# A change to a kernel

A Trainium2 kernel in Tile for eight cores. Each change is traced through the code before it is run; then its result is given, and at the end why.

## The inputs

From the reference program:

~~~python
kernel_name = 'mk_adaln_d1_jaxref_r4_0a29e5'
_drawn_inputs = setup_float32
def setup_float32(seed: int=0):
    np.random.seed(seed)
    _w = jnp.asarray
    def _L0_attn_setup():
        import jax, jax.numpy as jnp
        import numpy as np
        B, C, L = (64, 128, 1024)
        key = jax.random.key(0)
        x = jax.random.normal(key, (B, C, L), dtype=jnp.float32)
        return {'x': x}
    _L0_attn_in = _L0_attn_setup()
    def _L0_ffn_setup():
        import jax, jax.numpy as jnp
        import numpy as np
        D_MODEL = 1024
        D_FF = 2752
        key = jax.random.key(0)
        k1, k2, k3, k4 = jax.random.split(key, 4)
        x = jax.random.normal(k1, (2, 512, D_MODEL), dtype=jnp.float32)
        W_gate = jax.random.normal(k2, (D_FF, D_MODEL), dtype=jnp.float32) * D_MODEL ** (-0.5)
        W_up = jax.random.normal(k3, (D_FF, D_MODEL), dtype=jnp.float32) * D_MODEL ** (-0.5)
        W_down = jax.random.normal(k4, (D_MODEL, D_FF), dtype=jnp.float32) * D_FF ** (-0.5)
        return {'x': x, 'W_gate': W_gate, 'W_up': W_up, 'W_down': W_down}
    _L0_ffn_in = _L0_ffn_setup()
    _L0_c = _w((lambda *s: np.random.randn(*s).astype(np.float32) * 0.05)(2, 1024))
    _L0_wmod = _w((lambda *s: np.random.randn(*s).astype(np.float32) * 0.05)(1024, 6 * 1024) * 1024 ** (-0.5))
    _d = {'L0_attn_x': _L0_attn_in['x'], 'L0_ffn_W_gate': _L0_ffn_in['W_gate'], 'L0_ffn_W_up': _L0_ffn_in['W_up'], 'L0_ffn_W_down': _L0_ffn_in['W_down'], 'L0_c': _L0_c, 'L0_wmod': _L0_wmod}
    _x0 = _d['L0_attn_x']
    _d['L0_attn_x'] = jax.random.normal(jax.random.fold_in(jax.random.key(0), 1), (2, 2048, 1024), dtype=_x0.dtype)
    del _x0
    return _d
def setup_float32(seed=0):
    import zlib
    import numpy as np
    out = dict(_drawn_inputs(seed))
    spreads = {}
    factors = {}
    for name, (base, spread) in spreads.items():
        noise = np.random.default_rng([zlib.crc32(name.encode()), seed]).standard_normal(out[name].shape)
        drawn = base * np.exp(spread * noise) if base else spread * noise
        out[name] = jnp.asarray(drawn.astype(out[name].dtype))
    for name, factor in factors.items():
        out[name] = (out[name] * factor).astype(out[name].dtype)
    return out
def setup_inputs():
    return {k: jnp.asarray(v).astype(jnp.bfloat16) for k, v in setup_float32(0).items()}
~~~

## The kernel

This version passes the check below.

~~~python
import numpy as np
import concourse.bass as bass
import concourse.tile as tile
from concourse import mybir
from concourse.masks import make_identity
ALL = ("core_a", "core_b", "hbm")
BF = mybir.dt.bfloat16
F32 = mybir.dt.float32
ACTF = mybir.ActivationFunctionType
ALU = mybir.AluOpType
GROUPS = [list(range(8))]
NB = 8
NJ = 21
LEFT = 64
CHUNKS = [[0, 1, 2, 3, 4], [5, 6, 7, 8, 9], [10, 11, 12, 13, 14], [15, 16, 17, 18, 19, 20, 21]]
WDCH = [list(range(0, 11)), list(range(11, 22))]
def input_shard_spec():
    return {
        "L0_attn_x": (None, ALL, None),
        "L0_ffn_W_gate": (None, ALL),
        "L0_ffn_W_up": (None, ALL),
        "L0_ffn_W_down": (ALL, None),
    }
def kernel(tc, ins, outs):
    nc = tc.nc
    x_d = ins["L0_attn_x"]
    wg_d = ins["L0_ffn_W_gate"]
    wu_d = ins["L0_ffn_W_up"]
    wd_d = ins["L0_ffn_W_down"]
    c_d = ins["L0_c"]
    wm_d = ins["L0_wmod"]
    out = outs[0]
    sel_d = nc.inline_tensor(np.tile(np.eye(4, dtype=np.float32), (8, 1)), name="sel_tab")
    hl_d = nc.inline_tensor(np.kron(np.eye(8), np.tile(np.eye(2), (2, 1))).astype(np.float32), name="hl_tab")
    big = tc.tile_pool(name="big", bufs=1)
    per = tc.tile_pool(name="per", bufs=1)
    wrk = tc.tile_pool(name="wrk", bufs=3)
    with big as big, per as per, wrk as wrk, tc.tile_pool(name="drp", bufs=1, space=bass.MemoryType.DRAM) as drp:
        A0 = 0
        B0 = 45056
        C0 = B0 + 47104
        D0 = C0 + 22528
        E0 = D0 + 8704
        def tl(pool, shape, dt, name, **k):
            return pool.tile(shape, dt, name=name, **k)
        ch_cols = [sum(256 if j < NJ else 128 for j in ch) for ch in CHUNKS]
        ch_off = [A0, A0 + 20480, B0, B0 + 20480]
        V, SC, GP, PE = nc.vector, nc.scalar, nc.gpsimd, nc.tensor
        SC.preload_act_table_set("natural_log_exp_and_others")
        c_sb = tl(per, [16, 128], BF, "c_sb")
        SC.dma_start(c_sb[:], c_d[:, :].rearrange("b (k p) -> (b k) p", p=128))
        sel = tl(per, [32, 4], F32, "sel")
        hl = tl(per, [32, 16], F32, "hl")
        selb = tl(per, [32, 4], BF, "selb")
        SC.dma_start(sel[:], sel_d[:, :])
        SC.dma_start(hl[:], hl_d[:, :])
        pid = nc.sync.partition_id()
        xs = tl(big, [128, 4, 1024], BF, "xs", offset=B0)
        for i in (0, 2, 1, 3):
            nc.sync.dma_start(xs[:, i, :], x_d[i // 2, (i % 2) * 128:(i % 2 + 1) * 128, :])
        wm = [tl(big, [128, 8, 384], BF, f"wm{h}", offset=B0 + 8192 + 6144 * h) for h in range(2)]
        def load_wm(h):
            for u in range(2):
                nc.sync.dma_start(
                    wm[h][:, 4 * u:4 * u + 4, :],
                    wm_d[512 * u:512 * (u + 1), bass.ds(pid * 384 + 3072 * h, 384)].rearrange("(k p) c -> p k c", p=128))
        NE = 10
        wgu_e = [tl(big, [128, NE * 128], BF, f"w_e{u}", offset=D0 + 2560 * u) for u in range(2)]
        LT = (NJ - NE) * 128 + 128
        wgu_l = [tl(big, [128, LT], BF, f"w_l{u}", offset=B0 + 20480 + 3072 * u) for u in range(2)]
        wd_sb = tl(big, [128, 2752], BF, "wd_sb", offset=B0 + 28672)
        def load_early(j0, j1):
            for w_sb, w_d in zip(wgu_e, (wg_d, wu_d)):
                v = w_d[0:NJ * 128, :].rearrange("(p j) d -> p j d", j=NJ)
                nc.sync.dma_start(w_sb[:, j0 * 128:j1 * 128].rearrange("p (j d) -> p j d", d=128), v[:, j0:j1, :])
        def load_late():
            for w_sb, w_d in zip(wgu_l, (wg_d, wu_d)):
                v = w_d[0:NJ * 128, :].rearrange("(p j) d -> p j d", j=NJ)
                nc.sync.dma_start(w_sb[:, 0:(NJ - NE) * 128].rearrange("p (j d) -> p j d", d=128), v[:, NE:NJ, :])
                nc.sync.dma_start(w_sb[0:LEFT, (NJ - NE) * 128:], w_d[NJ * 128:2752, :])
            nc.sync.dma_start(wd_sb[:], wd_d[:, :])
        load_wm(0)
        load_early(0, 5)
        load_wm(1)
        load_early(5, NE)
        ident = tl(per, [128, 128], BF, "ident")
        make_identity(nc, ident[:])
        oh = tl(per, [128, 32], BF, "oh")
        V.memset(oh[:], 0.0)
        V.memset(oh[:, 0:1], 1.0)
        ones = tl(per, [128, 128], BF, "ones")
        V.memset(ones[:], 1.0 / 1024.0)
        epst = tl(per, [128, 1], F32, "epst")
        V.memset(epst[:], 1e-5)
        stage = [tl(per, [128, ch_cols[i]], BF, f"stage{i}") for i in range(4)]
        stage_d = [tl(per, [128, 11, 128], BF, f"stage_d{i}") for i in range(2)]
        V.memset(stage_d[1][:, 10, :], 0.0)
        x1T = tl(per, [128, NB, 512], BF, "x1T")
        h2 = tl(per, [128, NB, 512], BF, "h2")
        strow = tl(big, [128, 2, 1536], BF, "strow", offset=B0 + 36864)
        GP.memset(strow[64:128, :, 1024:1536], 0.0)
        K1 = tl(per, [128, 3, 8], F32, "K1")
        K2 = tl(per, [128, 3, 8], F32, "K2")
        K3 = tl(per, [128, 3, 8], F32, "K3")
        K4 = tl(per, [128, 3, 8], F32, "K4")
        GP.memset(K2[:, 2, :], 0.0)
        GP.memset(K3[:, 0, :], 0.0)
        def w_block(u, j):
            if j < NE:
                return wgu_e[u][:, j * 128:(j + 1) * 128]
            if j < NJ:
                return wgu_l[u][:, (j - NE) * 128:(j - NE + 1) * 128]
            return wgu_l[u][0:LEFT, (NJ - NE) * 128:]
        def transpose_chunk(i, alloc, evacs):
            blocks = []
            off = 0
            for j in CHUNKS[i]:
                for u in range(2):
                    n = 128 if j < NJ else LEFT
                    blocks.append((off, n, w_block(u, j), ident[0:n, 0:n]))
                    off += n
            n = 0
            while blocks:
                grp, blocks = blocks[:6], blocks[6:]
                pt = alloc([128, 1024], BF, "ptw")
                o0 = grp[0][0]
                for (o, m, src, idn) in grp:
                    PE.transpose(pt[:, o - o0:o - o0 + m], src, idn)
                e = grp[-1][0] + grp[-1][1]
                evacs[n % len(evacs)](stage[i][:, o0:e], pt[:, 0:e - o0])
                n += 1
        def transpose_wd(i, alloc, evacs):
            js = WDCH[i]
            for n, g in enumerate(range(0, 11, 6)):
                grp = js[g:g + 6]
                pt = alloc([128, 8, 128], BF, "ptd")
                for k, j in enumerate(grp):
                    if j < NJ:
                        src = wd_sb[:, 0:NJ * 128].rearrange("p (q j) -> p j q", j=NJ)[:, j, :]
                        PE.transpose(pt[:, k, :], src, ident[:])
                    else:
                        PE.transpose(pt[0:LEFT, k, :], wd_sb[:, NJ * 128:2752], ident[:])
                full = [j for j in grp if j < NJ]
                evacs[n % len(evacs)](stage_d[i][:, g:g + len(full), :], pt[:, 0:len(full), :])
                if len(full) < len(grp):
                    evacs[n % len(evacs)](stage_d[i][0:LEFT, g + len(full), :], pt[0:LEFT, len(full), :])
        wgu = [None] * 4
        def send_chunk(i):
            wgu[i] = tl(big, [128, 8, ch_cols[i]], BF, f"wgu{i}", offset=ch_off[i])
            with tc.collective(replica_groups=GROUPS, shared_outs=[wgu[i][:]], sems=1, stream=f"w{i % 2}") as cc:
                inc = cc.remote_dma_broadcast_einops(wgu[i][:], stage[i][:], remote_sem=cc.sems[0], repeat="R p f -> S p R f")
                cc.wait_inc(cc.sems[0], inc, acquire=[wgu[i][:]])
        psA = tc.tile_pool(name="psA", bufs=1, space=bass.MemoryType.PSUM)
        ET = mybir.EngineType
        sched = tc.manual_schedule(engines={ET.PE, ET.DVE, ET.Activation})
        sched.__enter__()
        with psA as ps:
            def trt(shape, dt, name):
                return tl(ps, shape, dt, name, tag="tr", bufs=2)
            def rowt(name):
                return tl(ps, [128, 512], F32, name, tag="row", bufs=2)
            def xbt(name):
                return tl(ps, [128, 512], F32, name, tag="xb", bufs=4)
            z = tl(big, [128, 4, 1024], BF, "z", offset=B0 + 20480)
            mv = tl(per, [128, 4, 2], F32, "mv")
            rs = tl(per, [128, 4], F32, "rs")
            junk = tl(big, [128, 1024], BF, "junk", offset=C0 + 20480)
            nm = tl(per, [128, 2], F32, "nm")
            qaa = tl(big, [128, 2, 1024], BF, "qaa", offset=C0)
            qab = tl(big, [128, 2, 1024], BF, "qab", offset=C0 + 4096)
            qbb = tl(big, [128, 2, 1024], BF, "qbb", offset=C0 + 8192)
            st = [tl(per, [128, 2, 6], F32, f"st{i}") for i in range(4)]
            def bn(i, h):
                V.bn_stats(st[i][:, h, :], xs[:, i, 512 * h:512 * (h + 1)])
            def aggr(i):
                V.bn_aggr(mv[:, i, :], st[i][:].rearrange("p a b -> p (a b)"))
            def rstd(i, sc=1.0):
                SC.activation(rs[:, i:i + 1], mv[:, i, 1:2], ACTF.Ln, bias=epst[:], scale=sc)
                SC.activation(rs[:, i:i + 1], rs[:, i:i + 1], ACTF.Exp, scale=-0.5)
            def zap(i):
                V.tensor_scalar(z[:, i, :], xs[:, i, :], mv[:, i, 0:1], rs[:, i:i + 1], op0=ALU.subtract, op1=ALU.mult)
            sp = [xbt("sp0"), xbt("sp1"), xbt("sp2")]
            def tsum(g, t, src):
                for h in range(2):
                    dst = sp[h][32 * g:32 * g + 32, :] if g < 4 else sp[2][32 * h:32 * h + 32, :]
                    PE.matmul(dst, oh[:], src[:, t, 512 * h:512 * (h + 1)], start=(t == 0), stop=(t == 1),
                              tile_position=(0, 32 * (g if g < 4 else h)))
            cT = tl(per, [128, 16], F32, "cT")
            th = tl(per, [128, 16], F32, "th")
            scT = tl(per, [128, 2, 16], BF, "scT")
            ps_c = trt([128, 16], BF, "ps_c")
            PE.transpose(ps_c[:], c_sb[:], ident[0:16, 0:16])
            bn(0, 0)
            bn(0, 1)
            aggr(0)
            SC.activation(junk[:], xs[:, 2, :], ACTF.Copy, accum_out=nm[:, 0:1])
            rstd(0)
            SC.activation(th[:], ps_c[:], ACTF.Exp, scale=-1.0)
            bn(1, 0)
            V.tensor_scalar(nm[:, 1:2], nm[:, 0:1], -1.0 / 1024.0, None, op0=ALU.mult)
            V.tensor_scalar(mv[:, 2, 0:1], nm[:, 0:1], 1.0 / 1024.0, None, op0=ALU.mult)
            SC.activation(junk[:], xs[:, 2, :], ACTF.Square, bias=nm[:, 1:2], accum_out=mv[:, 2, 1:2])
            bn(1, 1)
            aggr(1)
            V.tensor_copy(cT[:], ps_c[:])
            GP.tensor_scalar(th[:], th[:], 1.0, None, op0=ALU.add)
            zap(0)
            V.reciprocal(th[:], th[:])
            GP.tensor_tensor(th[:], th[:], cT[:], op=ALU.mult)
            GP.tensor_copy(scT[:, 0, :], th[:])
            GP.tensor_tensor(scT[:, 1, :], th[:], scT[:, 0, :], op=ALU.subtract)
            rstd(2, 1.0 / 1024.0)
            rstd(1)
            bn(3, 0)
            zap(2)
            GP.tensor_tensor(qbb[:, 0, :], z[:, 2, :], z[:, 2, :], op=ALU.mult)
            bn(3, 1)
            aggr(3)
            zap(1)
            SC.activation(qaa[:, 0, :], z[:, 0, :], ACTF.Square)
            rstd(3)
            SC.activation(qaa[:, 1, :], z[:, 1, :], ACTF.Square)
            V.tensor_tensor(qab[:, 0, :], z[:, 0, :], z[:, 2, :], op=ALU.mult)
            zap(3)
            V.tensor_tensor(qab[:, 1, :], z[:, 1, :], z[:, 3, :], op=ALU.mult)
            SA, CA, GA = range(3)
            scv = scT[:].rearrange("p u (b k) -> p (u b) k", k=8)
            def mod_rows(h):
                pm = rowt(f"pm{h}")
                for k in range(8):
                    PE.matmul(pm[0:4, 0:384], scv[:, :, k], wm[h][:, k, :], start=(k == 0), stop=(k == 7))
                row = tl(per, [4, 384], F32, f"modrow{h}")
                SC.copy(row[:], pm[0:4, 0:384])
                G = tl(per, [32, 384], F32, f"modG{h}")
                with tc.collective(replica_groups=GROUPS, shared_outs=[G[:]], sems=1, stream=f"mod{h}") as cc:
                    inc = cc.remote_dma_broadcast_einops(G[:], row[:], remote_sem=cc.sems[0], repeat="R b f -> S (R b) f")
                    cc.wait_inc(cc.sems[0], inc, acquire=[G[:]])
                return G
            def mod_cols(h, G, alloc):
                pc = alloc(f"pc{h}")[:, 0:48].rearrange("p (j c) -> p j c", j=3)
                for j in range(3):
                    PE.matmul(pc[:, j, :], G[:, j * 128:(j + 1) * 128], hl[:], start=True, stop=True)
                m = tl(per, [128, 2, 3, 8], F32, f"mod{h}")
                for b in range(2):
                    V.tensor_copy(
                        m[:, b].rearrange("p c k -> p (c k)").rearrange("p (r j) -> p r j", j=3),
                        pc.rearrange("p j (r b) -> p b r j", b=2)[:, b])
                return m
            za, zb = z[:, 0:2, :], z[:, 2:4, :]
            warm = trt([128, 512], F32, "warm")
            for _ in range(24):
                PE.matmul(warm[:, 0:128], ident[:], ident[:], start=True, stop=True)
            tsum(3, 0, za)
            tsum(2, 0, zb)
            G0 = mod_rows(0)
            V.tensor_tensor(qbb[:, 1, :], z[:, 3, :], z[:, 3, :], op=ALU.mult)
            tsum(0, 0, qaa)
            tsum(3, 1, za)
            tsum(1, 0, qab)
            tsum(0, 1, qaa)
            tsum(2, 1, zb)
            tsum(1, 1, qab)
            tsum(4, 0, qbb)
            tsum(4, 1, qbb)
            for i, p in enumerate((128, 128, 64)):
                cs = slice(512 * i, 512 * i + 512)
                SC.copy(strow[0:p, 0, cs], sp[i][0:p, :])
                V.tensor_tensor(strow[0:p, 1, cs], sp[i][0:p, :], strow[0:p, 0, cs], op=ALU.subtract)
            stG = tl(big, [32, 2, 1536], BF, "stG", offset=E0)
            with tc.collective(replica_groups=GROUPS, shared_outs=[stG[:]], sems=1, stream="stat") as cc:
                inc = cc.remote_dma_broadcast_einops(
                    stG[:].rearrange("p u f -> p (u f)"), strow[0:128:32].rearrange("p u f -> p (u f)"),
                    remote_sem=cc.sems[0], repeat="R q f -> S (R q) f")
                cc.wait_inc(cc.sems[0], inc, acquire=[stG[:]])
            transpose_chunk(0, trt, [SC.copy, V.tensor_copy])
            send_chunk(0)
            def clamp(eng, dst, src, shape):
                m = tl(wrk, shape, F32, "cl_m", tag="cl_m")
                s = tl(wrk, shape, F32, "cl_s", tag="cl_s")
                eng.scalar_tensor_tensor(m[:], src, -1.0, src, op0=ALU.mult, op1=ALU.max)
                eng.tensor_scalar(m[:], m[:], 0.25, None, op0=ALU.max)
                eng.tensor_scalar(s[:], src, 0.0, 2.0, op0=ALU.is_ge, op1=ALU.mult)
                eng.scalar_tensor_tensor(dst, s[:], -1.0, m[:], op0=ALU.add, op1=ALU.mult)
            NP = 4
            base = tl(big, [128, NB - NP, 512], BF, "base", offset=C0 + 16384)
            dg = tl(big, [128, 2, NB, 128], BF, "dg", offset=B0 + 8192)
            xb = [None] * NB
            def base_x(k):
                xb[k] = xbt(f"xb{k}")
                for i in range(4):
                    PE.matmul(xb[k][:, i * 128:(i + 1) * 128], xs[:, i, k * 128:(k + 1) * 128], ident[:], start=(i == 0), stop=False,
                              skip_group_check=True)
            def base_g(k, copy=True):
                for b in range(2):
                    PE.matmul(xb[k][:, 256 * b:256 * (b + 1)], dg[:, b, k, :], hT[:, k, 256 * b:256 * (b + 1)], start=False,
                              stop=(k >= 6), skip_group_check=True)
                if k >= 6:
                    SC.copy(base[:, k - NP, :], xb[k][:])
            V.tensor_copy(selb[:], sel[:])
            for k in (6, 7):
                base_x(k)
            mod = mod_cols(0, G0, rowt)
            A1 = tl(per, [128, 2, 8], F32, "A1")
            V.tensor_scalar(A1[:], mod[:, :, CA, :], 1.0, None, op0=ALU.add)
            g1 = tl(per, [128, 2, 8], F32, "g1")
            gg = tl(per, [128, 2, 8], F32, "gg")
            clamp(V, g1[:], mod[:, :, GA, :], [128, 2, 8])
            V.tensor_scalar(gg[:], g1[:], 2.0, None, op0=ALU.mult)
            Aa, Ab, sa_, sb_ = A1[:, 0, :], A1[:, 1, :], mod[:, 0, SA, :], mod[:, 1, SA, :]
            GP.tensor_tensor(K1[:, 0, :], Aa, Aa, op=ALU.mult)
            GP.tensor_tensor(K1[:, 1, :], Aa, Ab, op=ALU.mult)
            GP.tensor_tensor(K1[:, 2, :], Ab, Ab, op=ALU.mult)
            GP.tensor_tensor(K2[:, 1, :], Aa, sb_, op=ALU.mult)
            GP.tensor_tensor(K3[:, 1, :], Ab, sa_, op=ALU.mult)
            hT = tl(big, [128, NB, 512], BF, "hT", offset=B0 + 28672)
            Dt = tl(big, [128, NB, 256], BF, "Dt", offset=C0 + 12288)
            def h_blocks(blk, eng, mid=None):
                pt = trt([128, 2, 512], BF, "ptz")
                for u in range(2):
                    for i in range(4):
                        PE.transpose(pt[:, u, i * 128:(i + 1) * 128], z[:, i, (blk + u) * 128:(blk + u + 1) * 128], ident[:])
                for u in range(2):
                    k = blk + u
                    for b in range(2):
                        hs = slice(256 * b, 256 * b + 256)
                        if eng is SC:
                            SC.activation(hT[:, k, hs], pt[:, u, hs], ACTF.Identity,
                                          bias=mod[:, b, SA, k:k + 1], scale=A1[:, b, k:k + 1])
                        else:
                            V.tensor_scalar(hT[:, k, hs], pt[:, u, hs], A1[:, b, k:k + 1], mod[:, b, SA, k:k + 1],
                                            op0=ALU.mult, op1=ALU.add)
                    if u == 0 and mid is not None:
                        mid()
            def dmake(k):
                V.tensor_tensor(Dt[:, k, :], hT[:, k, 256:512], hT[:, k, 0:256], op=ALU.subtract)
            def dgmake(eng, k):
                for b in range(2):
                    eng.tensor_scalar(dg[:, b, k, :], ident[:], gg[:, b, k:k + 1], None, op0=ALU.mult)
            V.scalar_tensor_tensor(K2[:, 0, :], Aa, 2.0, sa_, op0=ALU.mult, op1=ALU.mult)
            V.scalar_tensor_tensor(K3[:, 2, :], Ab, 2.0, sb_, op0=ALU.mult, op1=ALU.mult)
            V.scalar_tensor_tensor(K4[:, 0, :], sa_, 2048.0, sa_, op0=ALU.mult, op1=ALU.mult)
            V.scalar_tensor_tensor(K4[:, 1, :], sa_, 2048.0, sb_, op0=ALU.mult, op1=ALU.mult)
            V.scalar_tensor_tensor(K4[:, 2, :], sb_, 2048.0, sb_, op0=ALU.mult, op1=ALU.mult)
            h_blocks(6, SC)
            h_blocks(0, V)
            G1 = mod_rows(1)
            for k in (0, 1):
                dgmake(GP, k)
            for k in (6, 7):
                GP.tensor_tensor(Dt[:, k, :], hT[:, k, 256:512], hT[:, k, 0:256], op=ALU.subtract)
            for k in (2, 3):
                dgmake(GP, k)
            ps_q = rowt("ps_q")[:, 0:40].rearrange("p (q k) -> p q k", k=8)
            for blk in range(NB):
                for u in range(2):
                    PE.matmul(ps_q[:, 0:4, blk], stG[:, u, blk * 128:(blk + 1) * 128], selb[:], start=(u == 0), stop=(u == 1))
            for v in range(4):
                for u in range(2):
                    PE.matmul(ps_q[:, 4, v:8:4], stG[:, u, 1024 + v * 128:1024 + (v + 1) * 128], selb[:, 0:2], start=(u == 0), stop=(u == 1))
            T = tl(per, [128, 4, 3, 8], F32, "T")
            S3 = tl(per, [128, 3, 8], F32, "S3")
            M = tl(per, [128, 2, 8], F32, "M")
            E = tl(per, [128, 2, 2, 8], F32, "E")
            kap = tl(per, [128, 2, 8], F32, "kap")
            QAA, QAB, ZA_, ZB_, QBB = 0, 1, 3, 2, 4
            for p, q in enumerate((QAA, QAB, QBB)):
                V.tensor_tensor(T[:, 0, p, :], ps_q[:, q, :], K1[:, p, :], op=ALU.mult)
            for t, (q, K) in enumerate(((ZA_, K2), (ZB_, K3))):
                V.tensor_tensor(T[:, 1 + t], K[:], ps_q[:, q:q + 1, :].to_broadcast([128, 3, 8]), op=ALU.mult)
            V.tensor_tensor(T[:, 0], T[:, 0], K4[:], op=ALU.add)
            V.tensor_tensor(T[:, 1], T[:, 1], T[:, 2], op=ALU.add)
            dgmake(V, 6)
            V.tensor_tensor(S3[:], T[:, 0], T[:, 1], op=ALU.add)
            dmake(0)
            V.tensor_tensor(M[:], S3[:, 0:2, :], S3[:, 1:3, :], op=ALU.max)
            dmake(1)
            V.tensor_tensor(E[:, 0], S3[:, 0:2, :], M[:], op=ALU.subtract)
            V.tensor_tensor(E[:, 1], S3[:, 1:3, :], M[:], op=ALU.subtract)
            h_blocks(2, SC, lambda: SC.activation(E[:], E[:], ACTF.Exp, scale=float(2048.0 ** -0.5)))
            for k in (0, 1):
                base_x(k)
                base_g(k)
            base_g(6)
            dgmake(V, 7)
            base_g(7)
            h_blocks(4, SC)
            V.tensor_tensor(M[:], E[:, 0], E[:, 1], op=ALU.add)
            V.reciprocal(M[:], M[:])
            V.tensor_tensor(M[:], M[:], g1[:], op=ALU.mult)
            dgmake(V, 4)
            V.tensor_tensor(kap[:, 0, :], E[:, 1, 0, :], M[:, 0, :], op=ALU.mult)
            V.scalar_tensor_tensor(kap[:, 1, :], E[:, 0, 1, :], -1.0, M[:, 1, :], op0=ALU.mult, op1=ALU.mult)
            dk = tl(big, [128, 2, 6, 128], BF, "dk", offset=C0)
            def kapmm(k):
                for b in range(2):
                    V.tensor_scalar(dk[:, b, k, :], ident[:], kap[:, b, k:k + 1], None, op0=ALU.mult)
                    PE.matmul(xb[k][:, 256 * b:256 * (b + 1)], dk[:, b, k, :], Dt[:, k, :], start=False, stop=True,
                              skip_group_check=True)
                SC.copy(x1T[:, k, :], xb[k][:])
            def stt(k):
                for b in range(2):
                    V.scalar_tensor_tensor(x1T[:, k, 256 * b:256 * (b + 1)], Dt[:, k, :], kap[:, b, k:k + 1],
                                           base[:, k - NP, 256 * b:256 * (b + 1)], op0=ALU.mult, op1=ALU.add)
            sqs = {k: tl(big, [128, 512], BF, f"sq{k}", offset=C0 + 4096 + 1024 * k) for k in range(8)}
            def square(eng, k):
                if eng is SC:
                    SC.activation(sqs[k][:], x1T[:, k, :], ACTF.Square)
                else:
                    eng.tensor_tensor(sqs[k][:], x1T[:, k, :], x1T[:, k, :], op=ALU.mult)
            def base_tr(k):
                xb[k] = trt([128, 512], F32, f"xb{k}")
                for i in range(4):
                    PE.matmul(xb[k][:, i * 128:(i + 1) * 128], xs[:, i, k * 128:(k + 1) * 128], ident[:], start=(i == 0), stop=False,
                              skip_group_check=True)
            ps_m = rowt("ps_m")
            ps_v = rowt("ps_v")
            sumn = [0, 0]
            def sums(w, k):
                PE.matmul((ps_m, ps_v)[w][:], ones[:], (x1T[:, k, :], sqs[k][:])[w], start=(sumn[w] == 0), stop=(sumn[w] == NB - 1))
                sumn[w] += 1
            kapmm(0)
            square(GP, 0)
            kapmm(1)
            square(GP, 1)
            for k in (2, 3):
                base_x(k)
                base_g(k)
            dmake(2)
            kapmm(2)
            dmake(3)
            kapmm(3)
            stt(6)
            dgmake(V, 5)
            for k in (4, 5):
                base_tr(k)
                base_g(k, False)
            dmake(4)
            kapmm(4)
            square(SC, 6)
            dmake(5)
            kapmm(5)
            stt(7)
            square(V, 2)
            square(SC, 7)
            square(V, 3)
            square(V, 4)
            square(V, 5)
            for w, k in ((0, 0), (0, 1), (0, 2), (0, 3), (0, 6), (1, 0), (1, 6), (0, 4), (1, 2), (0, 5), (1, 1), (1, 3), (0, 7),
                         (1, 4), (1, 7), (1, 5)):
                sums(w, k)
            mod2 = mod_cols(1, G1, lambda n: trt([128, 512], F32, n))
            load_late()
            mean = tl(big, [128, 512], BF, "mean", offset=C0 + 20480)
            msq = tl(big, [128, 512], F32, "msq", offset=C0)
            rst = tl(big, [128, 512], BF, "rst", offset=C0 + 21504)
            hf = [slice(0, 256), slice(256, 512)]
            for b in range(2):
                SC.activation(msq[:, hf[b]], ps_m[:, hf[b]], ACTF.Square)
            for b in range(2):
                V.tensor_tensor(msq[:, hf[b]], ps_v[:, hf[b]], msq[:, hf[b]], op=ALU.subtract)
            V.tensor_copy(mean[:], ps_m[:])
            for b in range(2):
                SC.activation(msq[:, hf[b]], msq[:, hf[b]], ACTF.Ln, bias=epst[:])
                SC.activation(rst[:, hf[b]], msq[:, hf[b]], ACTF.Exp, scale=-0.5)
            SB, CB, GB = range(3)
            A2 = tl(per, [128, 2, 8], F32, "A2")
            V.tensor_scalar(A2[:], mod2[:, :, CB, :], 1.0, None, op0=ALU.add)
            def xm(k):
                V.tensor_tensor(h2[:, k, :], x1T[:, k, :], mean[:], op=ALU.subtract)
            for k in range(3):
                xm(k)
            for k in range(NB):
                V.tensor_tensor(h2[:, k, :], h2[:, k, :], rst[:], op=ALU.mult)
                V.tensor_scalar(h2[:, k, 0:256], h2[:, k, 0:256], A2[:, 0, k:k + 1], mod2[:, 0, SB, k:k + 1], op0=ALU.mult, op1=ALU.add)
                SC.activation(h2[:, k, 256:512], h2[:, k, 256:512], ACTF.Identity, bias=mod2[:, 1, SB, k:k + 1], scale=A2[:, 1, k:k + 1])
                if k + 3 < NB:
                    xm(k + 3)
                if k == 1:
                    transpose_chunk(1, trt, [SC.copy])
                    send_chunk(1)
        psB = tc.tile_pool(name="psB", bufs=1, space=bass.MemoryType.PSUM, reuse_waits="tile")
        with psB as ps:
            def trb(shape, dt, name):
                return tl(ps, shape, dt, name, tag="tr", bufs=2)
            actv = tl(big, [128, 22, 512], BF, "actv", offset=C0)
            def wcol(j):
                for i, ch in enumerate(CHUNKS):
                    if j in ch:
                        return wgu[i], (j - ch[0]) * 256
            first = 3
            groups = [list(range(first))] + [[j] for j in range(first, NJ)]
            for grp in groups:
                pg = {}
                for j in grp:
                    pg[j] = (tl(ps, [128, 512], F32, "pg", tag="mm", bufs=6), tl(ps, [128, 512], F32, "pu", tag="mm", bufs=6))
                for r in range(NB):
                    for j in grp:
                        wt, o = wcol(j)
                        PE.matmul(pg[j][0][:], wt[:, r, o:o + 128], h2[:, r, :], start=(r == 0), stop=(r == 7))
                        PE.matmul(pg[j][1][:], wt[:, r, o + 128:o + 256], h2[:, r, :], start=(r == 0), stop=(r == 7))
                for j in grp:
                    sg = tl(wrk, [128, 512], BF, "sg", tag="t512", bufs=5)
                    SC.activation(sg[:], pg[j][0][:], ACTF.Silu)
                    V.tensor_tensor(actv[:, j, :], pg[j][1][:], sg[:], op=ALU.mult)
                if grp[0] == 0:
                    for i in (2, 3):
                        transpose_chunk(i, trb, [V.tensor_copy])
                    for i in range(2):
                        transpose_wd(i, trb, [V.tensor_copy])
                    for i in (2, 3):
                        send_chunk(i)
            wt, o = wcol(21)
            pl = tl(ps, [128, 512], F32, "pl", tag="mm", bufs=6)
            for r in range(NB):
                PE.matmul(pl[:], wt[:, r, o:o + 128], h2[:, r, :], start=(r == 0), stop=(r == 7))
            sg = tl(wrk, [128, 512], BF, "sg", tag="t512", bufs=5)
            up = tl(wrk, [64, 512], BF, "up", tag="up", bufs=1)
            SC.activation(sg[0:64, :], pl[0:64, :], ACTF.Silu)
            SC.copy(up[:], pl[64:128, :])
            V.tensor_tensor(actv[0:64, 21, :], up[:], sg[0:64, :], op=ALU.mult)
            sched.__exit__(None, None, None)
            wd = [tl(big, [128, 8, 11, 128], BF, f"wd{i}", offset=A0 + 22528 * i) for i in range(2)]
            with tc.collective(replica_groups=GROUPS, shared_outs=[wd[0][:], wd[1][:]], sems=2, stream="w") as cc:
                incs = []
                for i in range(2):
                    incs.append(cc.remote_dma_broadcast_einops(
                        wd[i][:].rearrange("p r a b -> p r (a b)"), stage_d[i][:].rearrange("p a b -> p (a b)"),
                        remote_sem=cc.sems[i], repeat="R p f -> S p R f"))
                for i in range(2):
                    cc.wait_inc(cc.sems[i], incs[i], acquire=[wd[i][:]])
            x1k = tl(big, [128, 4, 1024], BF, "x1k", offset=D0)
            for t in range(4):
                pt = tl(ps, [128, 1024], BF, "ptx", tag="tr", bufs=2)
                for blk in range(NB):
                    nc.tensor.transpose(pt[:, blk * 128:(blk + 1) * 128], x1T[:, blk, t * 128:(t + 1) * 128], ident[:])
                nc.vector.tensor_copy(x1k[:, t, :], pt[:])
            gb = tl(big, [128, 2, 1024], F32, "gb", offset=E0)
            idf = tl(big, [128, 128], F32, "idf", offset=D0 + 8192)
            make_identity(nc, idf[:])
            g2 = tl(per, [128, 2, 8], F32, "g2")
            clamp(V, g2[:], mod2[:, :, GB, :], [128, 2, 8])
            pgt = tl(ps, [16, 128], F32, "pgt", tag="tr", bufs=2)
            nc.tensor.matmul(pgt[:], g2[:].rearrange("p b k -> p (b k)"), idf[:], start=True, stop=True)
            g2r = tl(per, [16, 128], F32, "g2r")
            nc.vector.tensor_copy(g2r[:], pgt[:])
            gbd = drp.tile([2, 1024], F32, name="gbd")
            nc.sync.dma_start(gbd[:].rearrange("b (k p) -> (b k) p", p=128), g2r[:])
            for b in range(2):
                nc.sync.dma_start(gb[:, b, :], gbd[b:b + 1, :].to_broadcast([128, 1024]))
            for t in range(4):
                b = t // 2
                ob = tl(wrk, [128, 1024], BF, "ob", tag="ob", bufs=2)
                for h in range(2):
                    po = tl(ps, [128, 512], F32, "po", tag="mm", bufs=6)
                    for j in range(22):
                        kk = 128 if j < NJ else LEFT
                        nc.tensor.matmul(po[:], actv[0:kk, j, t * 128:(t + 1) * 128],
                                         wd[j // 11][0:kk, 4 * h:4 * h + 4, j % 11, :], start=(j == 0), stop=(j == 21))
                    tmp = tl(wrk, [128, 512], BF, "tmp", tag="t512", bufs=5)
                    nc.vector.tensor_tensor(tmp[:], po[:], gb[:, b, 512 * h:512 * (h + 1)], op=ALU.mult)
                    nc.vector.tensor_tensor(ob[:, 512 * h:512 * (h + 1)], tmp[:], x1k[:, t, 512 * h:512 * (h + 1)], op=ALU.add)
                rec = tl(big, [128, 8, 1024], BF, f"rec{t}", offset=B0 + 16384 * (t % 2))
                with tc.collective(replica_groups=GROUPS, shared_outs=[rec[:]], sems=1, stream="o") as cc:
                    inc = cc.remote_dma_broadcast_einops(rec[:], ob[:], remote_sem=cc.sems[0], repeat="R p f -> S p R f")
                    cc.wait_inc(cc.sems[0], inc, acquire=[rec[:]])
                nc.sync.dma_start(
                    out[b].rearrange("(r t p) d -> t p r d", r=8, t=2)[t % 2], rec[:])
~~~

## The check

Each version is built for the chip and then run in the instruction-level simulator with its race detector on. The run must end, and the outputs must be finite and agree with the reference within bounds. A version can fail by a data race, a semaphore race, a deadlock, NaN or inf, wrong values, a read of memory that it has not written, or a refusal by the build. The simulator fills memory that was never written with NaN and refuses most reads of bytes that still belong to an earlier tile. Tile gives a tile its slot at its first write; tiles of one tag take their slots in the order in which the code first writes them, while other ready work may be reordered; a deadlock over slots is found when the kernel is built.

## Change 1, to the kernel above

~~~diff
--- before.py
+++ after.py
@@ -3,6 +3,7 @@
 import concourse.tile as tile
 from concourse import mybir
 from concourse.masks import make_identity
+from concourse.replica_groups import get_cc_xor_peer_info
 ALL = ("core_a", "core_b", "hbm")
 BF = mybir.dt.bfloat16
 F32 = mybir.dt.float32
@@ -41,6 +42,9 @@
         C0 = B0 + 47104
         D0 = C0 + 22528
         E0 = D0 + 8704
+        F0 = E0 + 8192
+        H20 = F0 + 11008
+        X10 = H20 + 8192
         def tl(pool, shape, dt, name, **k):
             return pool.tile(shape, dt, name=name, **k)
         ch_cols = [sum(256 if j < NJ else 128 for j in ch) for ch in CHUNKS]
@@ -92,11 +96,11 @@
         V.memset(ones[:], 1.0 / 1024.0)
         epst = tl(per, [128, 1], F32, "epst")
         V.memset(epst[:], 1e-5)
-        stage = [tl(per, [128, ch_cols[i]], BF, f"stage{i}") for i in range(4)]
+        stage = [tl(big, [128, ch_cols[i]], BF, f"stage{i}", offset=F0 + 2560 * i) for i in range(4)]
         stage_d = [tl(per, [128, 11, 128], BF, f"stage_d{i}") for i in range(2)]
         V.memset(stage_d[1][:, 10, :], 0.0)
-        x1T = tl(per, [128, NB, 512], BF, "x1T")
-        h2 = tl(per, [128, NB, 512], BF, "h2")
+        x1T = tl(big, [128, NB, 512], BF, "x1T", offset=X10)
+        h2 = tl(big, [128, NB, 512], BF, "h2", offset=H20)
         strow = tl(big, [128, 2, 1536], BF, "strow", offset=B0 + 36864)
         GP.memset(strow[64:128, :, 1024:1536], 0.0)
         K1 = tl(per, [128, 3, 8], F32, "K1")
@@ -272,7 +276,7 @@
                     stG[:].rearrange("p u f -> p (u f)"), strow[0:128:32].rearrange("p u f -> p (u f)"),
                     remote_sem=cc.sems[0], repeat="R q f -> S (R q) f")
                 cc.wait_inc(cc.sems[0], inc, acquire=[stG[:]])
-            transpose_chunk(0, trt, [SC.copy, V.tensor_copy])
+            transpose_chunk(0, trt, [SC.copy])
             send_chunk(0)
             def clamp(eng, dst, src, shape):
                 m = tl(wrk, shape, F32, "cl_m", tag="cl_m")
@@ -445,26 +449,29 @@
             square(V, 3)
             square(V, 4)
             square(V, 5)
+            mod2 = mod_cols(1, G1, xbt)
+            SB, CB, GB = range(3)
+            A2 = tl(per, [128, 2, 8], F32, "A2")
+            V.tensor_scalar(A2[:], mod2[:, :, CB, :], 1.0, None, op0=ALU.add)
             for w, k in ((0, 0), (0, 1), (0, 2), (0, 3), (0, 6), (1, 0), (1, 6), (0, 4), (1, 2), (0, 5), (1, 1), (1, 3), (0, 7),
                          (1, 4), (1, 7), (1, 5)):
                 sums(w, k)
-            mod2 = mod_cols(1, G1, lambda n: trt([128, 512], F32, n))
             load_late()
             mean = tl(big, [128, 512], BF, "mean", offset=C0 + 20480)
             msq = tl(big, [128, 512], F32, "msq", offset=C0)
             rst = tl(big, [128, 512], BF, "rst", offset=C0 + 21504)
-            hf = [slice(0, 256), slice(256, 512)]
-            for b in range(2):
-                SC.activation(msq[:, hf[b]], ps_m[:, hf[b]], ACTF.Square)
-            for b in range(2):
-                V.tensor_tensor(msq[:, hf[b]], ps_v[:, hf[b]], msq[:, hf[b]], op=ALU.subtract)
+            SC.activation(msq[:], ps_m[:], ACTF.Square)
             V.tensor_copy(mean[:], ps_m[:])
-            for b in range(2):
-                SC.activation(msq[:, hf[b]], msq[:, hf[b]], ACTF.Ln, bias=epst[:])
-                SC.activation(rst[:, hf[b]], msq[:, hf[b]], ACTF.Exp, scale=-0.5)
-            SB, CB, GB = range(3)
-            A2 = tl(per, [128, 2, 8], F32, "A2")
-            V.tensor_scalar(A2[:], mod2[:, :, CB, :], 1.0, None, op0=ALU.add)
+            V.tensor_tensor(msq[:], ps_v[:], msq[:], op=ALU.subtract)
+            SC.activation(msq[:], msq[:], ACTF.Ln, bias=epst[:])
+            SC.activation(rst[:], msq[:], ACTF.Exp, scale=-0.5)
+            x1k = tl(big, [128, 4, 1024], BF, "x1k", offset=D0)
+            x1p = []
+            for t in range(4):
+                pt = tl(ps, [128, 1024], BF, f"ptx{t}", tag="xb", bufs=4)
+                for blk in range(NB):
+                    PE.transpose(pt[:, blk * 128:(blk + 1) * 128], x1T[:, blk, t * 128:(t + 1) * 128], ident[:])
+                x1p.append(pt)
             def xm(k):
                 V.tensor_tensor(h2[:, k, :], x1T[:, k, :], mean[:], op=ALU.subtract)
             for k in range(3):
@@ -475,24 +482,49 @@
                 SC.activation(h2[:, k, 256:512], h2[:, k, 256:512], ACTF.Identity, bias=mod2[:, 1, SB, k:k + 1], scale=A2[:, 1, k:k + 1])
                 if k + 3 < NB:
                     xm(k + 3)
-                if k == 1:
-                    transpose_chunk(1, trt, [SC.copy])
-                    send_chunk(1)
+                if k in (2, 4):
+                    SC.copy(x1k[:, k // 2 - 1, :], x1p[k // 2 - 1][:])
+            for t in (2, 3):
+                V.tensor_copy(x1k[:, t, :], x1p[t][:])
         psB = tc.tile_pool(name="psB", bufs=1, space=bass.MemoryType.PSUM, reuse_waits="tile")
         with psB as ps:
             def trb(shape, dt, name):
                 return tl(ps, shape, dt, name, tag="tr", bufs=2)
+            nmm = [0]
+            first_tr = trb([128, 512], F32, "tr_first")
+            first_m2 = tl(ps, [128, 512], F32, "m2_first", tag="m2", bufs=2)
+            del first_tr, first_m2
+            def mmt(name):
+                n = nmm[0] % 6
+                nmm[0] += 1
+                if n < 4:
+                    return tl(ps, [128, 512], F32, name, tag="m4", bufs=4)
+                return tl(ps, [128, 512], F32, name, tag="m2", bufs=2)
             actv = tl(big, [128, 22, 512], BF, "actv", offset=C0)
             def wcol(j):
                 for i, ch in enumerate(CHUNKS):
                     if j in ch:
                         return wgu[i], (j - ch[0]) * 256
-            first = 3
+            gb = tl(big, [128, 2, 1024], F32, "gb", offset=E0)
+            def gate_rows():
+                idf = tl(per, [128, 128], F32, "idf")
+                make_identity(nc, idf[:])
+                g2 = tl(per, [128, 2, 8], F32, "g2")
+                clamp(V, g2[:], mod2[:, :, GB, :], [128, 2, 8])
+                pgt = trb([16, 128], F32, "pgt")
+                PE.matmul(pgt[:], g2[:].rearrange("p b k -> p (b k)"), idf[:], start=True, stop=True)
+                g2r = tl(per, [16, 128], F32, "g2r")
+                V.tensor_copy(g2r[:], pgt[:])
+                gbd = drp.tile([2, 1024], F32, name="gbd")
+                nc.sync.dma_start(gbd[:].rearrange("b (k p) -> (b k) p", p=128), g2r[:])
+                for b in range(2):
+                    nc.sync.dma_start(gb[:, b, :], gbd[b:b + 1, :].to_broadcast([128, 1024]))
+            first = 2
             groups = [list(range(first))] + [[j] for j in range(first, NJ)]
             for grp in groups:
                 pg = {}
                 for j in grp:
-                    pg[j] = (tl(ps, [128, 512], F32, "pg", tag="mm", bufs=6), tl(ps, [128, 512], F32, "pu", tag="mm", bufs=6))
+                    pg[j] = (mmt("pg"), mmt("pu"))
                 for r in range(NB):
                     for j in grp:
                         wt, o = wcol(j)
@@ -503,14 +535,18 @@
                     SC.activation(sg[:], pg[j][0][:], ACTF.Silu)
                     V.tensor_tensor(actv[:, j, :], pg[j][1][:], sg[:], op=ALU.mult)
                 if grp[0] == 0:
+                    transpose_chunk(1, trb, [V.tensor_copy])
+                    send_chunk(1)
+                if grp[0] == 4:
                     for i in (2, 3):
                         transpose_chunk(i, trb, [V.tensor_copy])
+                        send_chunk(i)
                     for i in range(2):
                         transpose_wd(i, trb, [V.tensor_copy])
-                    for i in (2, 3):
-                        send_chunk(i)
+                if grp[0] == 6:
+                    gate_rows()
             wt, o = wcol(21)
-            pl = tl(ps, [128, 512], F32, "pl", tag="mm", bufs=6)
+            pl = mmt("pl")
             for r in range(NB):
                 PE.matmul(pl[:], wt[:, r, o:o + 128], h2[:, r, :], start=(r == 0), stop=(r == 7))
             sg = tl(wrk, [128, 512], BF, "sg", tag="t512", bufs=5)
@@ -518,9 +554,8 @@
             SC.activation(sg[0:64, :], pl[0:64, :], ACTF.Silu)
             SC.copy(up[:], pl[64:128, :])
             V.tensor_tensor(actv[0:64, 21, :], up[:], sg[0:64, :], op=ALU.mult)
-            sched.__exit__(None, None, None)
             wd = [tl(big, [128, 8, 11, 128], BF, f"wd{i}", offset=A0 + 22528 * i) for i in range(2)]
-            with tc.collective(replica_groups=GROUPS, shared_outs=[wd[0][:], wd[1][:]], sems=2, stream="w") as cc:
+            with tc.collective(replica_groups=GROUPS, shared_outs=[wd[0][:], wd[1][:]], sems=2, stream="wd") as cc:
                 incs = []
                 for i in range(2):
                     incs.append(cc.remote_dma_broadcast_einops(
@@ -528,40 +563,38 @@
                         remote_sem=cc.sems[i], repeat="R p f -> S p R f"))
                 for i in range(2):
                     cc.wait_inc(cc.sems[i], incs[i], acquire=[wd[i][:]])
-            x1k = tl(big, [128, 4, 1024], BF, "x1k", offset=D0)
-            for t in range(4):
-                pt = tl(ps, [128, 1024], BF, "ptx", tag="tr", bufs=2)
-                for blk in range(NB):
-                    nc.tensor.transpose(pt[:, blk * 128:(blk + 1) * 128], x1T[:, blk, t * 128:(t + 1) * 128], ident[:])
-                nc.vector.tensor_copy(x1k[:, t, :], pt[:])
-            gb = tl(big, [128, 2, 1024], F32, "gb", offset=E0)
-            idf = tl(big, [128, 128], F32, "idf", offset=D0 + 8192)
-            make_identity(nc, idf[:])
-            g2 = tl(per, [128, 2, 8], F32, "g2")
-            clamp(V, g2[:], mod2[:, :, GB, :], [128, 2, 8])
-            pgt = tl(ps, [16, 128], F32, "pgt", tag="tr", bufs=2)
-            nc.tensor.matmul(pgt[:], g2[:].rearrange("p b k -> p (b k)"), idf[:], start=True, stop=True)
-            g2r = tl(per, [16, 128], F32, "g2r")
-            nc.vector.tensor_copy(g2r[:], pgt[:])
-            gbd = drp.tile([2, 1024], F32, name="gbd")
-            nc.sync.dma_start(gbd[:].rearrange("b (k p) -> (b k) p", p=128), g2r[:])
-            for b in range(2):
-                nc.sync.dma_start(gb[:, b, :], gbd[b:b + 1, :].to_broadcast([128, 1024]))
+            obs = []
             for t in range(4):
                 b = t // 2
-                ob = tl(wrk, [128, 1024], BF, "ob", tag="ob", bufs=2)
                 for h in range(2):
-                    po = tl(ps, [128, 512], F32, "po", tag="mm", bufs=6)
+                    hs = slice(512 * h, 512 * (h + 1))
+                    po = mmt("po")
                     for j in range(22):
                         kk = 128 if j < NJ else LEFT
-                        nc.tensor.matmul(po[:], actv[0:kk, j, t * 128:(t + 1) * 128],
-                                         wd[j // 11][0:kk, 4 * h:4 * h + 4, j % 11, :], start=(j == 0), stop=(j == 21))
+                        PE.matmul(po[:], actv[0:kk, j, t * 128:(t + 1) * 128],
+                                  wd[j // 11][0:kk, 4 * h:4 * h + 4, j % 11, :], start=(j == 0), stop=(j == 21))
+                    ob = tl(big, [128, 512], BF, f"ob{t}{h}", offset=F0 + 1024 * len(obs))
                     tmp = tl(wrk, [128, 512], BF, "tmp", tag="t512", bufs=5)
-                    nc.vector.tensor_tensor(tmp[:], po[:], gb[:, b, 512 * h:512 * (h + 1)], op=ALU.mult)
-                    nc.vector.tensor_tensor(ob[:, 512 * h:512 * (h + 1)], tmp[:], x1k[:, t, 512 * h:512 * (h + 1)], op=ALU.add)
-                rec = tl(big, [128, 8, 1024], BF, f"rec{t}", offset=B0 + 16384 * (t % 2))
-                with tc.collective(replica_groups=GROUPS, shared_outs=[rec[:]], sems=1, stream="o") as cc:
-                    inc = cc.remote_dma_broadcast_einops(rec[:], ob[:], remote_sem=cc.sems[0], repeat="R p f -> S p R f")
-                    cc.wait_inc(cc.sems[0], inc, acquire=[rec[:]])
-                nc.sync.dma_start(
-                    out[b].rearrange("(r t p) d -> t p r d", r=8, t=2)[t % 2], rec[:])
+                    V.tensor_tensor(tmp[:], po[:], gb[:, b, hs], op=ALU.mult)
+                    V.tensor_tensor(ob[:], tmp[:], x1k[:, t, hs], op=ALU.add)
+                    obs.append((t, h, ob))
+            sched.__exit__(None, None, None)
+            rec_off = [B0 + 7168 * i for i in range(6)] + [H20, X10]
+            recs = [tl(big, [128, 7, 512], BF, f"rec{i}", offset=rec_off[i]) for i in range(8)]
+            with tc.collective(replica_groups=GROUPS, shared_outs=[q[:] for q in recs], sems=8, stream="out") as cc:
+                for arm in tc.SwitchCoreId(engines=[ET.Pool, ET.SP], n=128):
+                    rank = arm.logical % 8
+                    chip = arm.logical - rank
+                    if rank:
+                        peer = get_cc_xor_peer_info(arm.logical, rank)
+                        for i, (t, h, ob) in enumerate(obs):
+                            cc.remote_dma(recs[i][:, rank - 1, :], ob[:], remote_sem=cc.sems[i], pid=peer.peer_pid,
+                                          routing_id=peer.peer_routing_id, dma_engine_mask=peer.peer_dma_mask)
+                    else:
+                        inc = sum(get_cc_xor_peer_info(chip + q, q).peer_dma_mask.bit_count() for q in range(1, 8))
+                        for i, (t, h, ob) in enumerate(obs):
+                            ov = out[t // 2].rearrange("(r t p) d -> t p r d", r=8, t=2)[t % 2]
+                            hs = slice(512 * h, 512 * (h + 1))
+                            cc.wait_inc(cc.sems[i], inc, acquire=[recs[i][:]])
+                            nc.sync.dma_start(ov[:, 0, hs], ob[:])
+                            nc.sync.dma_start(ov[:, 1:8, hs], recs[i][:])
~~~

### Trace

**Step 1. The diff by hunk.**
- Import of `get_cc_xor_peer_info`.
- Offsets F0, H20 and X10 are added after E0.
- `stage`, `x1T` and `h2` move from `per` to fixed offsets in `big`.
- Chunk 0 is evacuated by ACT only.
- `mod_cols(1, …)` and `A2` move ahead of the sums, and its PSUM tag goes from `tr` to `xb`.
- The variance code loses its half-splitting.
- `x1k` at D0 and four `ptx` transposes (tag `xb`) move into the psA block. `transpose_chunk(1)` and `send_chunk(1)` leave it. ACT copies for t=0,1 sit at k=2,4, and DVE copies for t=2,3 follow the loop.
- psB gets tags `tr` 2, `m4` 4, `m2` 2. `first` becomes 2.
- Chunk 1 is transposed after group 0. Chunks 2 and 3 and `wd` follow group 4. `gate_rows` follows group 6.
- The output goes through `SwitchCoreId` and `remote_dma`; `sched.__exit__` moves to just before it.

**Step 2. New offsets.** A0=0, B0=45056, C0=92160, D0=114688, E0=123392, F0=131584, H20=142592, X10=150784, with the end at 158976. The stages start at F0+2560*i. The last has 6*256+128=1664 columns, or 3328 bytes, so it ends at F0+11008=H20. `h2` is 8*512*2=8192 bytes and ends at X10; `x1T` ends at 158976. These regions are mutually disjoint. `gb` takes E0 to F0 exactly, 8192 bytes; its predecessor there, `stG`, is last read by the `ps_q` matmuls.

**Step 3. PSUM in psA.** Tags `tr` 2, `row` 2 and `xb` 4 fill eight banks. After `xb0`..`xb3`, `xb6` and `xb7`, every `xb` tile has been evacuated by `SC.copy` before the sums, and `xb4`, `xb5` use `tr`. `pc1` takes one `xb` slot, evacuated by two DVE copies. `ptx0`..`ptx3` then take four slots: [128,1024] in BF is 2048 bytes, one bank. One of them waits for `pc1`, whose readers are earlier on DVE. Nothing waits backwards here.

**Step 4. Who owns D0 when `x1k` is first written?** The tile is `x1k = tl(big, [128, 4, 1024], BF, "x1k", offset=D0)`, 8192 bytes, 114688 to 122880. The earlier occupants are `wgu_e = [... offset=D0 + 2560 * u ...]`, each 1280 columns or 2560 bytes: 114688 to 117248 and 117248 to 119808. Both lie wholly inside `x1k`. No hunk moves `wgu_e`.

The readers of `wgu_e` go through `w_block(u, j)` with `if j < NE`, NE=10. Chunk 0 holds j=0..4 and chunk 1 holds j=5..9. So `transpose_chunk(1)` reads only `wgu_e`, and it is the last reader. `wgu_e` can be released only after those ten PE transposes.

Before the change those transposes stood at `k == 1` in the h2 loop, and `x1k` was written after `sched.__exit__`. Both ends have now moved, in opposite directions.

**Step 5. Does anything let the transposes run ahead of the `x1k` write?** The manual schedule covers `ET.PE, ET.DVE, ET.Activation` and is open across both blocks, so these engines keep their written order.

ACT order in the h2 loop:
- k=0, 1, 2: `SC.activation(h2[:, k, 256:512], …)`.
- k=2 then gives `SC.copy(x1k[:, 0, :], x1p[0][:])`, the first write of `x1k`. It needs the bytes at D0, hence the release of `wgu_e[0]` and `wgu_e[1]`.
- k=3: `SC.activation(h2[:, 3, 256:512], …)` stands behind that copy, as do k=4..7.

PE order after the `ptx` transposes:
- Group [0,1] runs r=0..7, `PE.matmul(pg[j][0][:], wt[:, r, o:o + 128], h2[:, r, :], …)`.
- r=0..2 can be served. r=3 reads all 512 columns of `h2[:, 3, :]`, including 256:512, which ACT has not written.
- `transpose_chunk(1, trb, [V.tensor_copy])` stands after the whole group under `if grp[0] == 0`.

The chain closes. The ACT copy at k=2 waits for the release of `wgu_e`. That release waits for PE's chunk 1 transposes. Those stand behind the r=3 matmul, which waits for ACT's k=3 activation, which stands behind the copy. No semaphore or DMA from another engine can break it, because every edge is a data need, a slot need or a fixed queue order.

**Step 6. Could the slot need be avoided?** The PSUM tile for chunk 1 comes from psB's `tr`, but having a bank does not help, since PE cannot reach those instructions. `x1k` is a single tile, so its slot spans all 8192 bytes, and its first slice at 114688 to 116736 overlaps `wgu_e[0]` directly even taken alone. The release depends on every accessor, and chunk 1 is an accessor on each core. The cycle is independent of timing.

**Step 7. The similar question for `wd_sb`.** `send_chunk(3)` now precedes `transpose_wd`. `wgu3` spans B0+20480 to B0+47104 and `wd_sb` spans B0+28672 to B0+34176, so they overlap. The write of `wgu3` must wait for the `wd` transposes. On PE these come directly after the chunk 3 transposes and ahead of j=5; the first consumer of `wgu3` is j=15. The broadcast's queue is not among the manually ordered engines, so it can be deferred. That is a delay, without a cycle in the printed lines.

**Step 8. psB.** Mm tiles alternate by `n % 6`: numbers 0..3 in `m4`, 4 and 5 in `m2`. Group 0 takes 0..3 and j=2 takes 4, 5; j=3 takes 6 and 7, back in `m4`, after the group 0 evacuations. `first_tr` and `first_m2` are never written or read. Chunk 1 reaches its consumer j=5 after `send_chunk(1)`, so that order is sound.

**Step 9. The output path.** `ob` tiles at F0+1024*i end at F0+8192, over the stages, which are drained by the broadcasts. `recs` are 7*512*2=7168 bytes; six end at B0+43008, and the other two fit over `h2` and `x1T`, whose readers are past. Each rank 1..7 fills slot `rank - 1` for eight semaphores, and the wait sums the seven mask counts. How the helper maps the peer's engine mask is not printed.

**Step 10. Weighing.** The cycle in Steps 4 and 5 holds on every schedule and is met first, when slots are assigned during the build. A stale read would need Tile to hand over `wgu_e`'s bytes early, which its release rule excludes. The output path's uncertainty comes later. The forecast is a deadlock over the D0 bytes between the `x1k` copy on ACT and chunk 1's transposes on PE.

Verdict before the run: it deadlocks (chance of passing: 4 in 100).

### Result

The version deadlocked.

~~~text
concourse.bass_interp.DeadlockException: Deadlock detected!
Tile wd0_1294 (needed by I-1297, InstRemoteDMABroadcastHostgenTriggerAnt from kernel.py::558) is waiting for a slot of tag 'offset=0 bytes=22528 bufs=1 align_bytes=32' of pool 'big' (bufs=1); live tiles on the bytes of that tag's free slots: wgu0_315, wgu1_780.
Tile wd1_1295 (needed by I-1297, InstRemoteDMABroadcastHostgenTriggerAnt from kernel.py::558) is waiting for a slot of tag 'offset=22528 bytes=22528 bufs=1 align_bytes=32' of pool 'big' (bufs=1); live tiles on the bytes of that tag's free slots: wgu1_780.
Tile x1k_643 (needed by I-695, InstTensorCopy from kernel.py::486) is waiting for a slot of tag 'offset=114688 bytes=8192 bufs=1 align_bytes=32' of pool 'big' (bufs=1); live tiles on the bytes of that tag's free slots: w_e0_122, w_e1_123.
If tiles on the same bytes must be live at the same time, give one of them other bytes, for example with offset= or a larger ring window.
Core 0, ins I-698, InstActivation from kernel.py::482 deadlocked waiting for instruction I-695, InstTensorCopy from kernel.py::486 to start in instruction I-698
Core 0, ins I-702, InstActivation from kernel.py::482 deadlocked waiting for instruction I-698, InstActivation from kernel.py::482 to start in instruction I-702
Core 0, ins I-704, InstTensorCopy from kernel.py::486 deadlocked waiting for instruction I-702, InstActivation from kernel.py::482 to start in instruction I-704
Core 0, ins I-707, InstActivation from kernel.py::482 deadlocked waiting for instruction I-704, InstTensorCopy from kernel.py::486 to start in instruction I-707
Core 0, ins I-710, InstActivation from kernel.py::482 deadlocked waiting for instruction I-707, InstActivation from kernel.py::482 to start in instruction I-710
Core 0, ins I-715, InstTensorCopy from kernel.py::488 deadlocked waiting for instruction I-714, InstTensorCopy from kernel.py::488 to start in instruction I-715
[cut]
~~~

## Trying a fix

Steps 4 and 5 found this fault: `x1k_643`, needed by I-695 at line 486, waits at offset 114688 for `w_e0_122` and `w_e1_123`. The repair must free the copy from that wait; separate bytes keep the new places of the copies and chunk 1.

~~~diff
--- before.py
+++ after.py
@@ -466,5 +466,5 @@
             SC.activation(msq[:], msq[:], ACTF.Ln, bias=epst[:])
             SC.activation(rst[:], msq[:], ACTF.Exp, scale=-0.5)
-            x1k = tl(big, [128, 4, 1024], BF, "x1k", offset=D0)
+            x1k = tl(big, [128, 4, 1024], BF, "x1k", offset=X10 + 8192)
             x1p = []
             for t in range(4):
~~~

`x1k` now takes 158976 to 167168, bytes that no other tile uses, so its copies need no release of `wgu_e`, and PE can reach chunk 1's transposes. The `wd` waits should clear with them. `big` grows by 8192 bytes; with roughly 23 KB in `per` and `wrk` the total stays near 190 KB, below 208 KiB. The main remaining risk is the untested output path through `SwitchCoreId`. Chance of passing: 82 in 100.

The patched version was refused by the build.

~~~text
ValueError: After the barrier signal I-1529 (kernel.py:584), a core can reach the end of the program without waiting for the barrier (by arm 4 of any switch_core_id). On that path, issue one of the tc.collective's transfers or signals, or call its wait_entry_barrier.
~~~

### A second try, on top of the first

The D0 deadlock no longer appears, and the build stops at a second fault that it hid. Counted from the diff, line 584 is the header of the `out` collective, so I-1529 is its barrier signal. Arms with a nonzero `rank` issue `cc.remote_dma`. The rank 0 arm issues no transfer: `cc.wait_inc` executes nothing, and its other DMAs are local. Arm 4 is likely such an arm; the numbering is not printed. The change set this off by putting every send on the `if rank:` side. The rank 0 arm needs a transfer or a barrier wait. A transfer uses only printed calls: rank 0 sends its first `ob` to rank 1, whose `recs[0]` is otherwise unused. Rank 1 must then announce that transfer's mask count.

~~~diff
--- before.py
+++ after.py
@@ -591,5 +591,10 @@
                             cc.remote_dma(recs[i][:, rank - 1, :], ob[:], remote_sem=cc.sems[i], pid=peer.peer_pid,
                                           routing_id=peer.peer_routing_id, dma_engine_mask=peer.peer_dma_mask)
+                        if rank == 1:
+                            cc.wait_inc(cc.sems[0], get_cc_xor_peer_info(chip, 1).peer_dma_mask.bit_count(), acquire=[recs[0][:]])
                     else:
+                        peer = get_cc_xor_peer_info(arm.logical, 1)
+                        cc.remote_dma(recs[0][:, 0, :], obs[0][2][:], remote_sem=cc.sems[0], pid=peer.peer_pid,
+                                      routing_id=peer.peer_routing_id, dma_engine_mask=peer.peer_dma_mask)
                         inc = sum(get_cc_xor_peer_info(chip + q, q).peer_dma_mask.bit_count() for q in range(1, 8))
                         for i, (t, h, ob) in enumerate(obs):
~~~

Every arm now issues a transfer of the `out` collective, so no path skips its barrier. Rank 0's own wait keeps the sum of seven masks, because the new send raises only rank 1's semaphore, and rank 1 announces that count. The bytes written there are never read. The risks are how the build matches announced counts to senders and whether an output that only rank 0 stores satisfies the check. Chance of passing: 70 in 100.

The patched version passed the check.

The run confirms that separate bytes for `x1k` together with a rank 0 send pass the check; it was not run on a chip. The patch cures both faults and gives up 8192 more bytes and a transfer whose data nobody reads. The reading of arm 4 was a guess. "needs a transfer or a barrier wait" is too narrow: a signal would also serve. A barrier wait in the rank 0 arm is another place to mend.

## Why change 1 failed

The rule for the deadlock, from message and code: a tile waits until the live tiles on its bytes are released, and `manual_schedule` keeps the written order on PE, DVE and ACT. In the passing kernel chunk 1 was transposed at `k == 1`, and `x1k` was written after `sched.__exit__`, so the readers of `wgu_e` came first.

The rule for the second fault, from the build's refusal: once a collective's barrier has been signalled, each path to the end of the program must wait for that barrier, through a transfer or signal of the collective or through `wait_entry_barrier`. A `cc.wait_inc` does not do this. The earlier output code was protected because every core issued `cc.remote_dma_broadcast_einops` in each collective, outside any arm.

On a chip. The build stops while the instructions are being ordered, so no program exists and nothing reaches a chip.

The trace in hindsight. Steps 4 and 5 decided the first result, and both their overlap and their loop hold. Step 5's serving of r=0..2 assumes psB banks free of `ptx`, a layout not printed; the cycle holds without it. Step 7's delay formed no cycle in the patched version, which keeps the late `wd` transposes and the psB tags. Step 9 left the engine mask open and did not ask whether the rank 0 arm waits for the collective's barrier. The build refused the output path for that once the deadlock was gone; the seven-core gather passed with the added send.

To carry over. When a change moves a tile's first write earlier, or moves the last reader of the tile on the same bytes later, follow the fixed engine queues from that write to the last reader, and check that no instruction queued behind the write is needed to reach the reader. When a collective's sends move into the arms of a switch, check that each arm, the one that only receives included, still waits for the barrier.
